# Perceiver block: cross-attention, causal self-attention and low-rank-corrected linear layer

A Trainium2 kernel in raw Bass, and a series of changes to it. Each change is traced through the code, then its result is given.

The kernel streams 98 context tiles through SBUF rings in 49 steps of two tiles. The PE forms scores, ACT takes exponentials, the vector engine normalizes, GpSimd forms the low halves of the split rows, and the PE accumulates the weighted rows in `bank[2]`. It then runs 16-head causal attention in four groups of four heads, a projection, and a linear layer with a low-rank correction, reusing the eight PSUM banks under several names. Each engine has its own instruction stream, and counted semaphores alone order them. `keep_warm` issues matmuls on a zero operand whose results nothing uses.

## The reference

~~~python
import numpy as np
import jax
import jax.numpy as jnp
def _softmax(x, axis=-1):
    return jax.nn.softmax(x, axis=axis)
def _gelu(x):
    return jax.nn.gelu(x, approximate=True)
def _silu(x):
    return jax.nn.silu(x)
def _sigmoid(x):
    return jax.nn.sigmoid(x)
def _layernorm(x, axis=-1, eps=1e-05):
    m = jnp.mean(x, axis=axis, keepdims=True)
    v = jnp.var(x, axis=axis, keepdims=True)
    return (x - m) / jnp.sqrt(v + eps)
def _scatter_add(tgt, idx, src, axis=0):
    return tgt.at[idx].add(src)
def _segment_sum(src, seg, n):
    return jax.ops.segment_sum(src, seg, n)
kernel_name = 'mk_perceiver_d1_seqx_r4_26162e'
def setup_inputs(seed: int=0):
    np.random.seed(seed)
    _w = jnp.asarray
    def _rec_inputs():
        import jax
        import jax.numpy as jnp
        _rk = jax.random.key(seed)
        x = 2.818e-05 + 1 * jax.random.normal(jax.random.fold_in(_rk, 1), (1, 128, 256), jnp.float32)
        _lenS = 128 - jax.random.randint(jax.random.fold_in(_rk, 7), (1,), 0, max(1, 128 // 4) + 1, jnp.int32)
        _lenS2 = 12544 - jax.random.randint(jax.random.fold_in(_rk, 8), (1,), 0, max(1, 12544 // 4) + 1, jnp.int32)
        _ctx_1024P = jax.random.normal(jax.random.fold_in(_rk, 11), (1, 16, 256), jnp.float32)
        _ctx_1024c = jax.random.dirichlet(jax.random.fold_in(_rk, 511), 0.3 * jnp.ones((16,), jnp.float32), (1, 12544))
        _ctx_1024t = jnp.einsum('bsk,bkd->bsd', _ctx_1024c, _ctx_1024P)
        _ctx_1024t = _ctx_1024t * jax.lax.rsqrt(jnp.mean(jnp.square(_ctx_1024t)) + 1e-12) * 0.953939
        ctx_1024 = -0.000392918 + 0.999932 * (_ctx_1024t + 0.3 * jax.random.normal(jax.random.fold_in(_rk, 611), (1, 12544, 256), jnp.float32))
        return (x, ctx_1024)
    x, ctx_1024 = _rec_inputs()
    def _L0_xattn_setup():
        import jax, jax.numpy as jnp
        import numpy as np
        key = jax.random.key(seed)
        k1, k2 = jax.random.split(key)
        B, S_ENC, S_DEC, D = (8, 512, 512, 256)
        enc_outputs = jax.random.normal(k1, (B, S_ENC, D), dtype=jnp.float32)
        dec_outputs = jax.random.normal(k2, (B, S_DEC, D), dtype=jnp.float32)
        return {'enc_outputs': enc_outputs, 'dec_outputs': dec_outputs}
    _L0_xattn_all = _L0_xattn_setup()
    _L0_xattn_in = {k: v for k, v in _L0_xattn_all.items() if k in ()}
    del _L0_xattn_all
    def _L0_attn_setup():
        import jax, jax.numpy as jnp
        import numpy as np
        import math
        N_HEAD = 16
        key = jax.random.key(seed)
        k1, k2, k3, k4, k5 = jax.random.split(key, 5)
        B, T, C = (8, 256, 256)
        scale = 0.02
        return {'x': jax.random.normal(k1, (B, T, C), dtype=jnp.float32), 'w_attn': jax.random.normal(k2, (C, 3 * C), dtype=jnp.float32) * scale, 'b_attn': jax.random.normal(k3, (3 * C,), dtype=jnp.float32) * scale, 'w_proj': jax.random.normal(k4, (C, C), dtype=jnp.float32) * scale, 'b_proj': jax.random.normal(k5, (C,), dtype=jnp.float32) * scale}
    _L0_attn_all = _L0_attn_setup()
    _L0_attn_in = {k: v for k, v in _L0_attn_all.items() if k in ('w_attn', 'b_attn', 'w_proj', 'b_proj')}
    del _L0_attn_all
    def _L0_ffn_setup():
        import jax, jax.numpy as jnp
        import numpy as np
        key = jax.random.key(seed)
        k1, k2, k3, k4, k5 = jax.random.split(key, 5)
        d_in, d_out, r = (256, 256, 32)
        x = jax.random.normal(k1, (8, 2048, d_in), dtype=jnp.float32)
        W = jax.random.normal(k2, (d_out, d_in), dtype=jnp.float32) * (1.0 / np.sqrt(d_in))
        b = jax.random.normal(k3, (d_out,), dtype=jnp.float32) * 0.01
        V_r = jax.random.normal(k4, (d_in, r), dtype=jnp.float32) * (1.0 / np.sqrt(d_in))
        C = jax.random.normal(k5, (d_out, r), dtype=jnp.float32) * (1.0 / np.sqrt(r))
        return {'x': x, 'W': W, 'b': b, 'V_r': V_r, 'C': C}
    _L0_ffn_all = _L0_ffn_setup()
    _L0_ffn_in = {k: v for k, v in _L0_ffn_all.items() if k in ('W', 'b', 'V_r', 'C')}
    del _L0_ffn_all
    return {'x': x, 'ctx_1024': ctx_1024, 'L0_attn_w_attn': _L0_attn_in['w_attn'], 'L0_attn_b_attn': _L0_attn_in['b_attn'], 'L0_attn_w_proj': _L0_attn_in['w_proj'], 'L0_attn_b_proj': _L0_attn_in['b_proj'], 'L0_ffn_W': _L0_ffn_in['W'], 'L0_ffn_b': _L0_ffn_in['b'], 'L0_ffn_V_r': _L0_ffn_in['V_r'], 'L0_ffn_C': _L0_ffn_in['C']}
def reference(x, ctx_1024, L0_attn_w_attn, L0_attn_b_attn, L0_attn_w_proj, L0_attn_b_proj, L0_ffn_W, L0_ffn_b, L0_ffn_V_r, L0_ffn_C):
    import jax
    import jax.numpy as jnp
    def _L0_xattn_ref(enc_outputs, dec_outputs):
        import jax, jax.numpy as jnp
        import numpy as np
        a_t = jnp.einsum('bed,btd->bet', enc_outputs, dec_outputs)
        a_t = jax.nn.softmax(a_t, axis=-1)
        c_t = jnp.einsum('bet,bed->btd', a_t, enc_outputs)
        return c_t
    def _L0_attn_ref(x, w_attn, b_attn, w_proj, b_proj):
        import jax, jax.numpy as jnp
        import numpy as np
        import math
        N_HEAD = 16
        B, T, C = x.shape
        H = N_HEAD
        hd = C // H
        qkv = jnp.einsum('btc,cd->btd', x, w_attn) + b_attn
        q, k, v = jnp.split(qkv, 3, axis=-1)
        def heads(t):
            return t.reshape(B, T, H, hd).transpose(0, 2, 1, 3)
        q, k, v = (heads(q), heads(k), heads(v))
        att = jnp.einsum('bhqd,bhkd->bhqk', q, k) * (1.0 / math.sqrt(hd))
        causal = jnp.tril(jnp.ones((T, T), dtype=bool))
        att = jnp.where(causal, att, jnp.float32(-jnp.inf))
        att = jax.nn.softmax(att, axis=-1)
        y = jnp.einsum('bhqk,bhkd->bhqd', att, v)
        y = y.transpose(0, 2, 1, 3).reshape(B, T, C)
        return jnp.einsum('btc,cd->btd', y, w_proj) + b_proj
    def _L0_ffn_ref(x, W, b, V_r, C):
        import jax, jax.numpy as jnp
        import numpy as np
        base = jnp.einsum('bsd,od->bso', x, W) + b
        correction = jnp.einsum('bsr,or->bso', jnp.einsum('bsd,dr->bsr', x, V_r), C)
        return base + correction
    x = x + _L0_xattn_ref(ctx_1024, _layernorm(x, axis=-1))
    x = x + _L0_attn_ref(_layernorm(x, axis=-1), L0_attn_w_attn, L0_attn_b_attn, L0_attn_w_proj, L0_attn_b_proj)
    x = x + _L0_ffn_ref(_layernorm(x, axis=-1), L0_ffn_W, L0_ffn_b, L0_ffn_V_r, L0_ffn_C)
    return x
_drawn_inputs = setup_inputs
def setup_inputs(seed=0):
    import zlib
    import numpy as np
    out = dict(_drawn_inputs(seed))
    spreads = {}
    factors = {'L0_attn_w_attn': 8.0,
     'L0_attn_b_attn': 8.0,
     'L0_attn_w_proj': 8.0,
     'L0_attn_b_proj': 61.369,
     'L0_ffn_W': 8.0,
     'L0_ffn_b': 64.0,
     'L0_ffn_V_r': 8.0,
     'L0_ffn_C': 8.0}
    for name, (base, spread) in spreads.items():
        noise = np.random.default_rng([zlib.crc32(name.encode()), seed]).standard_normal(out[name].shape)
        drawn = base * np.exp(spread * noise) if base else spread * noise
        out[name] = jnp.asarray(drawn.astype(out[name].dtype))
    for name, factor in factors.items():
        out[name] = (out[name] * factor).astype(out[name].dtype)
    return out
~~~

## The kernel

This version passes the check below.

~~~python
from contextlib import ExitStack
import concourse.bass as bass
from concourse import mybir
F32 = mybir.dt.float32
F32R = mybir.dt.float32r
BF16 = mybir.dt.bfloat16
ALU = mybir.AluOpType
ACT = mybir.ActivationFunctionType
AX_X = mybir.AxisListType.X
P = 128
NHEAD = 16
EPS = 1e-5
MASKED = -1e30
STEP = 2
UNROLL = 8
CHUNK = 4
RING = STEP * UNROLL
SLOTS = RING // CHUNK
LAG = 3
PEELED = 4
SPLITS = 4
def perceiver_kernel(nc, x, ctx_rows, ctx_cols, w_qk, b_qk, w_v, b_v, w_proj, b_proj,
                     w_ffn, b_ffn, v_r, c_t, out):
    T, D = x.shape
    DC = D // P
    TILES = ctx_rows.shape[1] // D
    STEPS = TILES // STEP
    LOADS = -(-TILES // CHUNK)
    HD = D // NHEAD
    GROUPS = 4
    HM = NHEAD // GROUPS
    def head_of(j, m):
        return (m // 2) * (NHEAD // DC) + 2 * j + m % 2
    R = v_r.shape[-1]
    HA = HD + 1
    SCALE = float(HD) ** -0.5
    assert T == P and TILES % STEP == 0 and RING % CHUNK == 0
    with ExitStack() as ctx:
        def sb(name, shape, dt=F32):
            return ctx.enter_context(nc.sbuf_tensor(name, shape, dt))
        def psum(name, shape):
            return ctx.enter_context(nc.psum_tensor(name, shape, F32))
        def sem(name):
            return ctx.enter_context(nc.semaphore(name))
        x0 = sb("x0", [P, D])
        x1 = sb("x1", [P, D])
        x2 = sb("x2", [P, D])
        x1_bias = sb("x1_bias", [P, D])
        x2_bias = sb("x2_bias", [P, D])
        x3 = sb("x3", [P, D])
        normed = sb("normed", [P, D])
        normed_t = sb("normed_t", [P, DC, P])
        query_t = sb("query_t", [P, DC, P])
        bn = sb("bn", [P, 6])
        mean_var = sb("mean_var", [P, 2])
        var_eps = sb("var_eps", [P, 1])
        zeros = sb("zeros", [P, P])
        minus_half = sb("minus_half", [P, 1])
        rstd = sb("rstd", [P, 1])
        rows_ring = sb("rows_ring", [P, RING, D])
        cols_ring = sb("cols_ring", [P, RING, DC, P])
        neg_max = sb("neg_max", [P, 2, STEP])
        exps = sb("exps", [P, 2, STEP, P])
        sums = sb("sums", [P, 2, STEP])
        inv_sums = sb("inv_sums", [P, 2, STEP])
        probs = sb("probs", [P, SPLITS, STEP, 2, P], F32R)
        rows_split = sb("rows_split", [P, SPLITS, STEP, 2, D], F32R)
        ident = sb("ident", [P, P])
        ident_bf = sb("ident_bf", [P, P], BF16)
        mask = sb("mask", [P, P], BF16)
        warm = sb("warm", [P, 512], BF16)
        ones = sb("ones", [1, P])
        in_head = sb("in_head", [P, P // HD])
        parity = sb("parity", [P, 2])
        wqk_sb = sb("wqk_sb", [P, DC, 2 * DC, P])
        bqk_sb = sb("bqk_sb", [P, 2 * DC])
        wv_sb = sb("wv_sb", [P, DC, D])
        bv_sb = sb("bv_sb", [1, D])
        wproj_sb = sb("wproj_sb", [P, DC, D])
        bproj_sb = sb("bproj_sb", [P, D])
        wffn_sb = sb("wffn_sb", [P, DC, D])
        bffn_sb = sb("bffn_sb", [P, D])
        vr_sb = sb("vr_sb", [P, DC, R])
        ct_sb = sb("ct_sb", [R, D])
        q_t = sb("q_t", [P, DC, P])
        k_t = sb("k_t", [P, DC, 2, P])
        v_ones = sb("v_ones", [P, NHEAD, HA])
        head_max = sb("head_max", [P, GROUPS, HM])
        shifted = sb("shifted", [P, GROUPS, HM, P])
        head_exp = sb("head_exp", [P, GROUPS, HM, P])
        head_exp_t = sb("head_exp_t", [P, GROUPS, HM, P])
        head_inv = sb("head_inv", [P, NHEAD])
        y = sb("y", [P, NHEAD, HD])
        y_t = sb("y_t", [P, DC, P])
        low_t = sb("low_t", [R, P])
        bank = [psum(f"bank{i}", [P, 512]) for i in range(8)]
        scores = [bank[0], bank[1]]
        weighted = bank[2]
        turn = bank[5]
        head_scores = [bank[0], bank[1], bank[3], bank[4]]
        q_ps, k_ps, v_ps = bank[7], [bank[6], bank[5]], bank[2]
        exp_t_ps = [bank[7], bank[6], bank[5], bank[0]]
        y_ps = bank[2]
        proj_ps, low_ps, ffn_ps = bank[3], bank[0], bank[4]
        x_landed = sem("x_landed")
        warm_ready = sem("warm_ready")
        rows_landed = [sem(f"rows_landed{i}") for i in range(SLOTS)]
        cols_landed = [sem(f"cols_landed{i}") for i in range(SLOTS)]
        weights_landed = sem("weights_landed")
        consts_ready = sem("consts_ready")
        pool_step = sem("pool_step")
        dve_step = sem("dve_step")
        stats_ready = sem("stats_ready")
        rstd_ready = sem("rstd_ready")
        normed_ready = sem("normed_ready")
        turned = sem("turned")
        turn_copied = sem("turn_copied")
        scores_ready = sem("scores_ready")
        max_ready = sem("max_ready")
        exps_ready = sem("exps_ready")
        probs_high = sem("probs_high")
        probs_ready = sem("probs_ready")
        rows_high = sem("rows_high")
        rows_ready = sem("rows_ready")
        summed = sem("summed")
        x1_ready = sem("x1_ready")
        x1_bias_ready = sem("x1_bias_ready")
        x2_ready = sem("x2_ready")
        x2_bias_ready = sem("x2_bias_ready")
        q_ready = sem("q_ready")
        k_ready = sem("k_ready")
        v_ready = sem("v_ready")
        q_copied = sem("q_copied")
        k_copied = sem("k_copied")
        parity_ready = sem("parity_ready")
        v_copied = sem("v_copied")
        head_scores_ready = sem("head_scores_ready")
        head_max_ready = sem("head_max_ready")
        shifted_ready = sem("shifted_ready")
        head_exp_ready = sem("head_exp_ready")
        exp_turned = sem("exp_turned")
        exp_t_copied = [sem(f"exp_t_copied{j}") for j in range(GROUPS)]
        y_summed = sem("y_summed")
        y_ready = sem("y_ready")
        y_turned = sem("y_turned")
        y_t_copied = sem("y_t_copied")
        proj_ready = sem("proj_ready")
        low_ready = sem("low_ready")
        low_copied = sem("low_copied")
        ffn_ready = sem("ffn_ready")
        x3_ready = sem("x3_ready")
        out_stored = sem("out_stored")
        weights = [(wqk_sb, w_qk), (bqk_sb, b_qk), (wv_sb, w_v), (bv_sb, b_v),
                   (wproj_sb, w_proj), (bproj_sb, b_proj.to_broadcast([P, D])), (wffn_sb, w_ffn), (bffn_sb, b_ffn.to_broadcast([P, D])),
                   (vr_sb, v_r), (ct_sb, c_t)]
        NCONSTS = 8
        WARM_START, WARM_X, WARM_NORM1, WARM_HEADS, WARM_Y, WARM_NORM2 = 4, 2, 10, 0, 1, 4
        block = ctx.enter_context(nc.Block())
        LOOPS = (STEPS - PEELED) // UNROLL
        def pipeline(eng, step):
            for s in range(PEELED):
                step(s, s)
            with eng.Fori(0, LOOPS) as i:
                for k in range(UNROLL):
                    step((PEELED + k) % UNROLL, UNROLL * i + (PEELED + k))
            for s in range(PEELED + LOOPS * UNROLL, STEPS + LAG):
                step(s % UNROLL, s)
        @block.sync
        def _(sp):
            sp.dma_start(x0[:], x).then_inc(x_landed, 16)
            def load(slot, first, count, used):
                ring = slice(slot * CHUNK, slot * CHUNK + count)
                if used is not None:
                    sp.wait_ge(scores_ready, used)
                sp.dma_start(cols_ring[:, ring].rearrange("p t c e -> p (t c e)"),
                             ctx_cols[:, bass.ds(first * D, count * D)]).then_inc(cols_landed[slot], 16)
                if used is not None:
                    sp.wait_ge(rows_ready, used)
                sp.dma_start(rows_ring[:, ring].rearrange("p t d -> p (t d)"),
                             ctx_rows[:, bass.ds(first * D, count * D)]).then_inc(rows_landed[slot], 16)
            for n in range(SLOTS):
                load(n, n * CHUNK, CHUNK, None)
            full = TILES // CHUNK // SLOTS
            with sp.Fori(1, full) as i:
                for slot in range(SLOTS):
                    load(slot, i * RING + slot * CHUNK, CHUNK,
                         i * UNROLL + (slot * CHUNK // STEP - UNROLL + CHUNK // STEP))
            for n in range(full * SLOTS, LOADS):
                load(n % SLOTS, n * CHUNK, min(CHUNK, TILES - n * CHUNK), (n - SLOTS + 1) * CHUNK // STEP)
            for dst, src in weights:
                sp.dma_start(dst[:], src).then_inc(weights_landed, 16)
            sp.wait_ge(x3_ready, 1)
            sp.dma_start(out, x3[:]).then_inc(out_stored, 16)
            sp.wait_ge(out_stored, 16)
        @block.gpsimd
        def _(pool):
            pool.memset(ident[:], 0.0).then_inc(pool_step, 1)
            pool.memset(ident_bf[:], 0.0).then_inc(pool_step, 1)
            pool.memset(mask[:], 0.0).then_inc(pool_step, 1)
            pool.memset(in_head[:], 1.0).then_inc(pool_step, 1)
            pool.memset(minus_half[:], -0.5).then_inc(consts_ready, 1)
            pool.memset(ones[:], 1.0).then_inc(consts_ready, 1)
            pool.memset(zeros[:], 0.0).then_inc(consts_ready, 1)
            pool.memset(v_ones[:], 1.0).then_inc(consts_ready, 1)
            pool.wait_ge(pool_step, 4)
            pool.affine_select(out=ident[:], in_=ident[:], compare_op=ALU.not_equal, fill=1.0, base=0,
                               pattern=[[-1, P]], channel_multiplier=1).then_inc(consts_ready, 1)
            pool.affine_select(out=ident_bf[:], in_=ident_bf[:], compare_op=ALU.not_equal, fill=1.0, base=0,
                               pattern=[[-1, P]], channel_multiplier=1).then_inc(consts_ready, 1)
            pool.affine_select(out=mask[:], in_=mask[:], compare_op=ALU.is_ge, fill=MASKED, base=0,
                               pattern=[[-1, P]], channel_multiplier=1).then_inc(consts_ready, 1)
            pool.affine_select(out=in_head[:], in_=in_head[:], compare_op=ALU.is_ge, fill=0.0, base=0,
                               pattern=[[-HD, P // HD]], channel_multiplier=1).then_inc(pool_step, 1)
            pool.wait_ge(pool_step, 5)
            pool.affine_select(out=in_head[:], in_=in_head[:], compare_op=ALU.is_ge, fill=0.0, base=HD - 1,
                               pattern=[[HD, P // HD]], channel_multiplier=-1).then_inc(consts_ready, 1)
            pool.wait_ge(consts_ready, NCONSTS)
            def inverse_std(n):
                pool.wait_ge(stats_ready, n + 1)
                pool.tensor_tensor(rstd[:], var_eps[:], minus_half[:], ALU.pow).then_inc(rstd_ready, 1)
            def step(k, s):
                if isinstance(s, int) and s >= STEPS:
                    return
                b = k % SPLITS
                pool.wait_ge(rows_high, s + 1)
                pool.tensor_tensor(rows_split[:, b, :, 1, :], rows_ring[:, k * STEP:(k + 1) * STEP, :],
                                   rows_split[:, b, :, 0, :].bitcast(F32), ALU.subtract).then_inc(rows_ready, 1)
            inverse_std(0)
            pipeline(pool, step)
            inverse_std(1)
            pool.wait_ge(x1_ready, 1)
            pool.wait_ge(weights_landed, 16 * len(weights))
            pool.tensor_tensor(x1_bias[:], x1[:], bproj_sb[:], ALU.add).then_inc(x1_bias_ready, 1)
            inverse_std(2)
            pool.wait_ge(x2_ready, 1)
            pool.tensor_tensor(x2_bias[:], x2[:], bffn_sb[:], ALU.add).then_inc(x2_bias_ready, 1)
        @block.tensor
        def _(pe):
            def turn_normed(n):
                pe.wait_ge(normed_ready, n + 1)
                for c in range(DC):
                    last = pe.transpose(turn[:, c * P:(c + 1) * P], normed[:, c * P:(c + 1) * P], ident[:])
                last.then_inc(turned, 1)
            def step(k, s):
                static = isinstance(s, int)
                if not static or s < STEPS:
                    if k % (CHUNK // STEP) == 0:
                        slot = k * STEP // CHUNK
                        pe.wait_ge(cols_landed[slot], 16 * (s // UNROLL + 1) if static
                                   else 2 * s + (16 - 2 * k))
                    if not static or s >= 2:
                        pe.wait_ge(exps_ready, s - 1)
                    for t in range(STEP):
                        for c in range(DC):
                            last = pe.matmul(scores[k % 2][:, t * P:(t + 1) * P],
                                             cols_ring[:, k * STEP + t, c, :], query_t[:, c, :],
                                             start=(c == 0), stop=(c == DC - 1))
                    last.then_inc(scores_ready, 1)
                if not static or s >= LAG:
                    b = k - LAG
                    pe.wait_ge(probs_ready, s - LAG + 1)
                    pe.wait_ge(rows_ready, s - LAG + 1)
                    for t in range(STEP):
                        pe.matmul(weighted[:], probs[:, b % SPLITS, t, 0, :],
                                  rows_split[:, b % SPLITS, t].rearrange("p i d -> p (i d)"),
                                  start=False, stop=False, skip_group_check=True)
                        last = pe.matmul(weighted[:, 0:D], probs[:, b % SPLITS, t, 1, :],
                                         rows_split[:, b % SPLITS, t, 0, :], start=False,
                                         stop=(static and s == STEPS + LAG - 1 and t == STEP - 1),
                                         skip_group_check=True)
                    last.then_inc(summed, 1)
            def keep_warm(count, into=turn):
                for _ in range(count):
                    pe.matmul(into[:], warm[:, 0:P], warm[:], start=True, stop=True)
            def mask_scores(j):
                pe.matmul(head_scores[j][:], ident_bf[:], mask[:].unsqueeze(1).to_broadcast([P, HM, P]),
                          start=True, stop=False, skip_group_check=True)
            pe.wait_ge(warm_ready, 1)
            keep_warm(WARM_START)
            pe.wait_ge(consts_ready, NCONSTS)
            mask_scores(2)
            mask_scores(3)
            keep_warm(WARM_X)
            turn_normed(0)
            pe.matmul(weighted[:, 0:D], ident[:], x0[:], start=True, stop=False, skip_group_check=True)
            pe.matmul(weighted[:, D:2 * D], zeros[:], x0[:], start=False, stop=False, skip_group_check=True)
            pe.wait_ge(turn_copied, 1)
            pipeline(pe, step)
            pe.wait_ge(exps_ready, STEPS)
            mask_scores(0)
            mask_scores(1)
            pe.wait_ge(weights_landed, 16 * len(weights))
            pe.wait_ge(x1_ready, 1)
            pe.matmul(v_ps[:, 0:D], ones[:], bv_sb[:], start=True, stop=False, skip_group_check=True)
            keep_warm(WARM_NORM1)
            turn_normed(1)
            pe.wait_ge(turn_copied, 2)
            for n in range(2 * DC):
                ps = q_ps[:, n * P:(n + 1) * P] if n < DC else k_ps[n - DC][:, 0:P]
                for c in range(DC):
                    last = pe.matmul(ps, wqk_sb[:, c, n, :], normed_t[:, c, :], start=(c == 0), stop=(c == DC - 1))
                if n == DC - 1:
                    last.then_inc(q_ready, 1)
                elif n >= DC:
                    last.then_inc(k_ready, 1)
            for c in range(DC):
                last = pe.matmul(v_ps[:, 0:D], normed_t[:, c, :], wv_sb[:, c, :], start=False,
                                 stop=(c == DC - 1), skip_group_check=True)
            last.then_inc(v_ready, 1)
            pe.wait_ge(q_copied, 1)
            pe.wait_ge(k_copied, 1)
            for j in range(GROUPS):
                rows = slice(32 * j, 32 * j + 32)
                for m in range(HM):
                    last = pe.matmul(head_scores[j][:, m * P:(m + 1) * P], q_t[rows, m // 2, :],
                                     k_t[rows, m // 2, m % 2, :], start=False, stop=True, skip_group_check=True)
                last.then_inc(head_scores_ready, 1)
            def weigh_values(j):
                pe.wait_ge(exp_t_copied[j], 1)
                if j == 0:
                    pe.wait_ge(v_copied, 1)
                for m in range(HM):
                    h = head_of(j, m)
                    last = pe.matmul(y_ps[:, h * HA:(h + 1) * HA], head_exp_t[:, j, m, :], v_ones[:, h, :],
                                     start=True, stop=True, skip_group_check=True)
                last.then_inc(y_summed, 1)
            for j in range(GROUPS):
                pe.wait_ge(head_exp_ready, j + 1)
                for m in range(HM):
                    last = pe.transpose(exp_t_ps[j][:, m * P:(m + 1) * P], head_exp[:, j, m, :], ident[:])
                last.then_inc(exp_turned, 1)
                keep_warm(WARM_HEADS)
                if j >= 1:
                    weigh_values(j - 1)
                    if j < GROUPS - 1:
                        keep_warm(WARM_HEADS)
            weigh_values(GROUPS - 1)
            keep_warm(WARM_Y)
            pe.wait_ge(y_ready, 1)
            for c in range(DC):
                last = pe.transpose(turn[:, c * P:(c + 1) * P],
                                    y[:].rearrange("p h d -> p (h d)")[:, c * P:(c + 1) * P], ident[:])
            last.then_inc(y_turned, 1)
            pe.wait_ge(y_t_copied, 1)
            for c in range(DC):
                last = pe.matmul(proj_ps[:, 0:D], y_t[:, c, :], wproj_sb[:, c, :], start=(c == 0),
                                 stop=(c == DC - 1))
            last.then_inc(proj_ready, 1)
            keep_warm(WARM_NORM2)
            turn_normed(2)
            pe.wait_ge(turn_copied, 3)
            for c in range(DC):
                last = pe.matmul(low_ps[0:R, 0:P], vr_sb[:, c, :], normed_t[:, c, :], start=(c == 0),
                                 stop=(c == DC - 1))
            last.then_inc(low_ready, 1)
            for c in range(DC):
                pe.matmul(ffn_ps[:, 0:D], normed_t[:, c, :], wffn_sb[:, c, :], start=(c == 0), stop=False)
            pe.wait_ge(low_copied, 1)
            pe.matmul(ffn_ps[:, 0:D], low_t[:], ct_sb[:], start=False, stop=True).then_inc(ffn_ready, 1)
        @block.scalar
        def _(act):
            def exp_step(k, s):
                static = isinstance(s, int)
                if static and s >= STEPS:
                    return
                if k % (CHUNK // STEP) == 0:
                    slot = k * STEP // CHUNK
                    act.wait_ge(rows_landed[slot], 16 * (s // UNROLL + 1) if static else 2 * s + (16 - 2 * k))
                if not static or s >= SPLITS:
                    act.wait_ge(summed, s - (SPLITS - 1))
                act.copy(rows_split[:, k % SPLITS, :, 0, :], rows_ring[:, k * STEP:(k + 1) * STEP, :])\
                   .then_inc(rows_high, 1)
                b = k % 2
                act.wait_ge(max_ready, s + 1)
                if not static or s >= 2:
                    act.wait_ge(probs_ready, s - 1)
                for t in range(STEP):
                    last = act.activation(exps[:, b, t, :], scores[b][:, t * P:(t + 1) * P], ACT.Exp,
                                          bias=neg_max[:, b, t:t + 1], accum_out=sums[:, b, t:t + 1])
                last.then_inc(exps_ready, 1)
            pipeline(act, exp_step)
            act.wait_ge(weights_landed, 16 * len(weights))
            act.wait_ge(q_ready, 1)
            for c in range(DC):
                last = act.activation(q_t[:, c, :], q_ps[:, c * P:(c + 1) * P], ACT.Identity, bias=bqk_sb[:, c:c + 1])
            last.then_inc(q_copied, 1)
            def copy_exp_t(j):
                act.wait_ge(exp_turned, j + 1)
                act.copy(head_exp_t[:, j].rearrange("p m q -> p (m q)"), exp_t_ps[j][:])\
                   .then_inc(exp_t_copied[j], 1)
            for j in range(GROUPS):
                if j % 2 == 0:
                    act.wait_ge(head_max_ready, j // 2 + 1)
                    for m in range(HM):
                        last = act.activation(head_exp[:, j, m, :], head_scores[j][:, m * P:(m + 1) * P], ACT.Exp,
                                              bias=head_max[:, j, m:m + 1], scale=SCALE)
                    last.then_inc(head_exp_ready, 1)
                else:
                    act.wait_ge(shifted_ready, j // 2 + 1)
                    act.activation(head_exp[:, j], shifted[:, j], ACT.Exp, scale=SCALE).then_inc(head_exp_ready, 1)
                if j == 0:
                    act.wait_ge(v_ready, 1)
                    act.copy(v_ones[:, :, 0:HD], v_ps[:, 0:D].rearrange("p (h d) -> p h d", h=NHEAD)).then_inc(v_copied, 1)
                if j == 2:
                    copy_exp_t(1)
            copy_exp_t(3)
            act.wait_ge(low_ready, 1)
            act.copy(low_t[:], low_ps[0:R, 0:P]).then_inc(low_copied, 1)
        @block.vector
        def _(dve):
            link_count = [0]
            def link(ins):
                link_count[0] += 1
                ins.then_inc(dve_step, 1)
                dve.wait_ge(dve_step, link_count[0])
            def layer_norm(n, src):
                link(dve.bn_stats(bn[:], src[:]))
                link(dve.bn_aggr(mean_var[:], bn[:]))
                dve.tensor_scalar(var_eps[:], mean_var[:, 1:2], EPS, None, ALU.add).then_inc(stats_ready, 1)
                if n == 2:
                    dve.tensor_scalar(normed[:], src[:], mean_var[:, 0:1], None, ALU.subtract).then_inc(normed_ready, 1)
                    return
                dve.wait_ge(rstd_ready, n + 1)
                dve.tensor_scalar(normed[:], src[:], mean_var[:, 0:1], rstd[:, 0:1], ALU.subtract, ALU.mult)\
                   .then_inc(normed_ready, 1)
            def copy_turn(n, dst):
                dve.wait_ge(turned, n + 1)
                dve.tensor_copy(dst[:].rearrange("p c t -> p (c t)"), turn[:, 0:D]).then_inc(turn_copied, 1)
            dve.memset(warm[:], 0.0).then_inc(warm_ready, 1)
            dve.wait_ge(x_landed, 16)
            layer_norm(0, x0)
            copy_turn(0, query_t)
            links_before = link_count[0]
            def step(k, s):
                static = isinstance(s, int)
                normalizes = (not static or s >= 1) and not (static and s > STEPS)
                if normalizes:
                    b, pb = (k - 1) % 2, (k - 1) % SPLITS
                    dve.wait_ge(exps_ready, s)
                    dve.reciprocal(inv_sums[:, b, :], sums[:, b, :]).then_inc(dve_step, 1)
                if not static or s < STEPS:
                    dve.wait_ge(scores_ready, s + 1)
                    dve.tensor_reduce(neg_max[:, k % 2, :],
                                      scores[k % 2][:, 0:STEP * P].rearrange("p (t q) -> p t q", q=P),
                                      AX_X, ALU.max, negate=True).then_inc(max_ready, 1)
                if normalizes:
                    if not static or s > SPLITS:
                        dve.wait_ge(summed, s - SPLITS)
                    dve.wait_ge(dve_step, s + links_before)
                    for t in range(STEP):
                        dve.tensor_scalar(probs[:, pb, t, 0, :], exps[:, b, t, :], inv_sums[:, b, t:t + 1],
                                          None, ALU.mult).then_inc(probs_high, 1)
                    for t in range(STEP):
                        dve.wait_ge(probs_high, STEP * s - (STEP - 1 - t))
                        last = dve.scalar_tensor_tensor(probs[:, pb, t, 1, :], exps[:, b, t, :],
                                                        inv_sums[:, b, t:t + 1], probs[:, pb, t, 0, :].bitcast(F32),
                                                        ALU.mult, ALU.subtract)
                    last.then_inc(probs_ready, 1)
            pipeline(dve, step)
            link_count[0] += STEPS
            dve.wait_ge(consts_ready, NCONSTS)
            dve.tensor_reduce(parity[:], in_head[:].rearrange("p (h e) -> p e h", e=2), AX_X, ALU.add)\
               .then_inc(parity_ready, 1)
            dve.wait_ge(weights_landed, 16 * len(weights))
            dve.wait_ge(summed, STEPS)
            link(dve.tensor_copy(x0[:], weighted[:, D:2 * D]))
            dve.tensor_tensor(x1[:], weighted[:, 0:D], x0[:], ALU.add).then_inc(x1_ready, 1)
            dve.wait_ge(x1_ready, 1)
            layer_norm(1, x1)
            copy_turn(1, normed_t)
            dve.wait_ge(parity_ready, 1)
            for c in range(DC):
                dve.wait_ge(k_ready, c + 1)
                for e in range(2):
                    last = dve.tensor_scalar(k_t[:, c, e, :], k_ps[c][:, 0:P], bqk_sb[:, DC + c:DC + c + 1],
                                             parity[:, e:e + 1], ALU.add, ALU.mult)
            last.then_inc(k_copied, 1)
            def copy_exp_t(j):
                dve.wait_ge(exp_turned, j + 1)
                dve.tensor_copy(head_exp_t[:, j].rearrange("p m q -> p (m q)"), exp_t_ps[j][:])\
                   .then_inc(exp_t_copied[j], 1)
            for j in range(GROUPS):
                dve.wait_ge(head_scores_ready, j + 1)
                s_view = head_scores[j][:].rearrange("p (m k) -> p m k", k=P)
                if j % 2 == 0:
                    link(dve.tensor_reduce(head_max[:, j, :], s_view, AX_X, ALU.max, negate=True))
                    dve.tensor_scalar(head_max[:, j, :], head_max[:, j, :], SCALE, None, ALU.mult)\
                       .then_inc(head_max_ready, 1)
                else:
                    link(dve.tensor_reduce(head_max[:, j, :], s_view, AX_X, ALU.max))
                    dve.tensor_tensor(shifted[:, j], s_view,
                                      head_max[:, j, :].unsqueeze(2).to_broadcast([P, HM, P]),
                                      ALU.subtract).then_inc(shifted_ready, 1)
                    if j == 1:
                        copy_exp_t(0)
            copy_exp_t(2)
            dve.wait_ge(y_summed, GROUPS)
            y_view = y_ps[:, 0:NHEAD * HA].rearrange("p (h a) -> p h a", a=HA)
            link(dve.reciprocal(head_inv[:], y_view[:, :, HD]))
            dve.tensor_tensor(y[:], y_view[:, :, 0:HD], head_inv[:].unsqueeze(2).to_broadcast([P, NHEAD, HD]),
                              ALU.mult).then_inc(y_ready, 1)
            dve.wait_ge(y_turned, 1)
            dve.tensor_copy(y_t[:].rearrange("p c t -> p (c t)"), turn[:, 0:D]).then_inc(y_t_copied, 1)
            dve.wait_ge(proj_ready, 1)
            dve.wait_ge(x1_bias_ready, 1)
            dve.tensor_tensor(x2[:], proj_ps[:, 0:D], x1_bias[:], ALU.add).then_inc(x2_ready, 1)
            dve.wait_ge(x2_ready, 1)
            layer_norm(2, x2)
            copy_turn(2, normed_t)
            dve.wait_ge(ffn_ready, 1)
            dve.wait_ge(x2_bias_ready, 1)
            dve.wait_ge(rstd_ready, 3)
            dve.scalar_tensor_tensor(x3[:], ffn_ps[:, 0:D], rstd[:, 0:1], x2_bias[:], ALU.mult, ALU.add)\
               .then_inc(x3_ready, 1)
def kernel(**inputs):
    import numpy as np
    import concourse.bacc as bacc
    from concourse import mybir as mb
    from concourse.bass_utils import run_bass_kernel_spmd
    x = np.asarray(inputs["x"])[0]
    context = np.asarray(inputs["ctx_1024"])[0]
    w_attn = np.asarray(inputs["L0_attn_w_attn"])
    b_attn = np.asarray(inputs["L0_attn_b_attn"])
    D = x.shape[1]
    DC, TILES = D // P, context.shape[0] // P
    def chunked(w):
        return np.ascontiguousarray(w.reshape(-1, P, w.shape[-1]).transpose(1, 0, 2))
    tiles = context.reshape(TILES, P, DC, P)
    arrays = {
        "x": x,
        "ctx_rows": tiles.transpose(1, 0, 2, 3).reshape(P, TILES * D),
        "ctx_cols": tiles.transpose(3, 0, 2, 1).reshape(P, TILES * D),
        "w_qk": chunked(w_attn[:, 0:2 * D]).reshape(P, DC, 2 * DC, P),
        "b_qk": b_attn[0:2 * D].reshape(2 * DC, P).T,
        "w_v": chunked(w_attn[:, 2 * D:]),
        "b_v": b_attn[None, 2 * D:],
        "w_proj": chunked(np.asarray(inputs["L0_attn_w_proj"])),
        "b_proj": np.asarray(inputs["L0_attn_b_proj"])[None],
        "w_ffn": chunked(np.asarray(inputs["L0_ffn_W"]).T),
        "b_ffn": np.asarray(inputs["L0_ffn_b"])[None],
        "v_r": chunked(np.asarray(inputs["L0_ffn_V_r"])),
        "c_t": np.asarray(inputs["L0_ffn_C"]).T,
    }
    arrays = {f"{name}_dram": np.ascontiguousarray(a) for name, a in arrays.items()}
    nc = bacc.Bacc("TRN2", target_bir_lowering=False, num_devices=1)
    args = [nc.dram_tensor(name, a.shape, mb.dt.from_np(a.dtype), kind="ExternalInput").ap()
            for name, a in arrays.items()]
    out = nc.dram_tensor("out_dram", x.shape, mb.dt.from_np(x.dtype), kind="ExternalOutput").ap()
    perceiver_kernel(nc, *args, out)
    result = run_bass_kernel_spmd(nc, [arrays], core_ids=[0])
    return result.results[0]["out_dram"][None]
~~~

## The check

Each version is built for the chip and then run in the instruction-level simulator with its race detector on. The run must end, and the outputs must be finite and agree with the reference within bounds. A version can fail by a data race (a PSUM bank conflict among them), a semaphore race, a deadlock, NaN or inf, wrong values, a read of memory that it has not written, or a refusal by the build. The simulator fills memory that was never written with NaN and refuses most reads of bytes that still belong to an earlier tile.

## Change 1, to the kernel above

~~~diff
--- before.py
+++ after.py
@@ -154,7 +154,7 @@
                    (wproj_sb, w_proj), (bproj_sb, b_proj.to_broadcast([P, D])), (wffn_sb, w_ffn), (bffn_sb, b_ffn.to_broadcast([P, D])),
                    (vr_sb, v_r), (ct_sb, c_t)]
         NCONSTS = 8
-        WARM_START, WARM_X, WARM_NORM1, WARM_HEADS, WARM_Y, WARM_NORM2 = 4, 2, 10, 0, 1, 4
+        WARM_START, WARM_X, WARM_NORM1, WARM_HEADS, WARM_Y, WARM_NORM2 = 4, 2, 10, 2, 1, 4
         block = ctx.enter_context(nc.Block())
         LOOPS = (STEPS - PEELED) // UNROLL
         def pipeline(eng, step):
@@ -269,9 +269,9 @@
                                          stop=(static and s == STEPS + LAG - 1 and t == STEP - 1),
                                          skip_group_check=True)
                     last.then_inc(summed, 1)
-            def keep_warm(count, into=turn):
+            def keep_warm(count, into=turn[:]):
                 for _ in range(count):
-                    pe.matmul(into[:], warm[:, 0:P], warm[:], start=True, stop=True)
+                    pe.matmul(into, warm[:, 0:P], warm[:, 0:into.shape[-1]], start=True, stop=True)
             def mask_scores(j):
                 pe.matmul(head_scores[j][:], ident_bf[:], mask[:].unsqueeze(1).to_broadcast([P, HM, P]),
                           start=True, stop=False, skip_group_check=True)
@@ -317,8 +317,6 @@
                 last.then_inc(head_scores_ready, 1)
             def weigh_values(j):
                 pe.wait_ge(exp_t_copied[j], 1)
-                if j == 0:
-                    pe.wait_ge(v_copied, 1)
                 for m in range(HM):
                     h = head_of(j, m)
                     last = pe.matmul(y_ps[:, h * HA:(h + 1) * HA], head_exp_t[:, j, m, :], v_ones[:, h, :],
@@ -329,11 +327,11 @@
                 for m in range(HM):
                     last = pe.transpose(exp_t_ps[j][:, m * P:(m + 1) * P], head_exp[:, j, m, :], ident[:])
                 last.then_inc(exp_turned, 1)
-                keep_warm(WARM_HEADS)
+                keep_warm(WARM_HEADS, y_ps[:, NHEAD * HA:])
                 if j >= 1:
                     weigh_values(j - 1)
                     if j < GROUPS - 1:
-                        keep_warm(WARM_HEADS)
+                        keep_warm(WARM_HEADS, y_ps[:, NHEAD * HA:])
             weigh_values(GROUPS - 1)
             keep_warm(WARM_Y)
             pe.wait_ge(y_ready, 1)
@@ -384,6 +382,8 @@
             for c in range(DC):
                 last = act.activation(q_t[:, c, :], q_ps[:, c * P:(c + 1) * P], ACT.Identity, bias=bqk_sb[:, c:c + 1])
             last.then_inc(q_copied, 1)
+            act.wait_ge(v_ready, 1)
+            act.copy(v_ones[:, :, 0:HD], v_ps[:, 0:D].rearrange("p (h d) -> p h d", h=NHEAD)).then_inc(v_copied, 1)
             def copy_exp_t(j):
                 act.wait_ge(exp_turned, j + 1)
                 act.copy(head_exp_t[:, j].rearrange("p m q -> p (m q)"), exp_t_ps[j][:])\
@@ -398,9 +398,6 @@
                 else:
                     act.wait_ge(shifted_ready, j // 2 + 1)
                     act.activation(head_exp[:, j], shifted[:, j], ACT.Exp, scale=SCALE).then_inc(head_exp_ready, 1)
-                if j == 0:
-                    act.wait_ge(v_ready, 1)
-                    act.copy(v_ones[:, :, 0:HD], v_ps[:, 0:D].rearrange("p (h d) -> p h d", h=NHEAD)).then_inc(v_copied, 1)
                 if j == 2:
                     copy_exp_t(1)
             copy_exp_t(3)
~~~

The change sets `WARM_HEADS` to 2, points those matmuls at the columns of `y_ps` past `NHEAD * HA`, moves the `v_ones` copy ahead of the head exponentials and drops the PE's wait on `v_copied`. Two things are to be checked: whether `head_exp_ready` orders the copy's read of `v_ps` before the first warm-up write, and whether `v_ones` is complete when `weigh_values(0)` reads it.

`v_ps` and `y_ps` are both `bank[2]`. ACT now waits for `v_ready`, copies `v_ps[:, 0:D]` into `v_ones`, and then enters the head loop, where the fourth Exp of `j == 0` carries the first `head_exp_ready` increment. The PE raises `v_ready` before it waits on `q_copied` or `k_copied`, so the earlier copy blocks nothing. The first warm-up matmul into `y_ps` stands behind `pe.wait_ge(head_exp_ready, j + 1)` at `j == 0`. The Trainium skill, "PSUM — Partial Sum Buffer", gives ScalarE a strict FIFO queue and has attached increments fire at completion. A count of 1 therefore covers the copy's read.

`weigh_values(0)` runs at `j == 1`, after the PE has seen `head_exp_ready` at 2, so the copied columns of `v_ones` are in place. Column `HD` holds the 1.0 of the memset counted in `consts_ready`, which the PE awaited at 8 long before. The value products fill columns 0 to 271 and the warm-ups 272 to 511. Every one uses `start=True`, so no sum depends on the cleared bits.

Verdict: it passes the check.

Result: the version passed the check.

## Change 2, to the kernel above

~~~diff
--- before.py
+++ after.py
@@ -486,13 +486,13 @@
                     link(dve.tensor_reduce(head_max[:, j, :], s_view, AX_X, ALU.max, negate=True))
                     dve.tensor_scalar(head_max[:, j, :], head_max[:, j, :], SCALE, None, ALU.mult)\
                        .then_inc(head_max_ready, 1)
+                    if j == 2:
+                        copy_exp_t(0)
                 else:
                     link(dve.tensor_reduce(head_max[:, j, :], s_view, AX_X, ALU.max))
                     dve.tensor_tensor(shifted[:, j], s_view,
                                       head_max[:, j, :].unsqueeze(2).to_broadcast([P, HM, P]),
                                       ALU.subtract).then_inc(shifted_ready, 1)
-                    if j == 1:
-                        copy_exp_t(0)
             copy_exp_t(2)
             dve.wait_ge(y_summed, GROUPS)
             y_view = y_ps[:, 0:NHEAD * HA].rearrange("p (h a) -> p h a", a=HA)
~~~

The change moves the vector engine's `copy_exp_t(0)` from the end of iteration `j == 1` to the end of iteration `j == 2`. Two things are to be checked: whether the waits on `exp_turned`, `exp_t_copied[0]`, `head_max_ready` and `head_exp_ready` still form no cycle, and whether `exp_t_ps[0]` keeps its transposes until the later copy has read them.

The moved `copy_exp_t(0)` waits for `exp_turned` at 1. The PE supplies that at `j == 0` once `head_exp_ready` is 1, which needs `head_max_ready` at 1 from the vector engine's own first iteration. The vector engine reaches the copy after its third reduction, and `head_scores_ready` at 3 is already due, because the PE issues all four score groups before its transpose loop. While the PE sits in `weigh_values(0)` on `exp_t_copied[0]`, it has already issued the transposes of `j == 0` and `j == 1`. ACT needs `head_max_ready` at 2, raised just before the copy, and `exp_turned` at 2 for `copy_exp_t(1)`. No wait leads back to the copy, so there is no cycle.

`exp_t_ps[0]` is `bank[7]`. Its earlier use, `q_ps`, ended with `q_copied`, which the PE awaited. After the transposes of `j == 0` the PE writes `bank[6]`, `bank[5]`, `bank[0]` and `bank[2]` in the loop, and `bank[2]`, `bank[5]`, `bank[3]`, `bank[0]` and `bank[4]` afterwards. Nothing writes `bank[7]` again, and `weigh_values(0)` still waits for the copied tile.

Verdict: it passes the check.

Result: the version passed the check.

## Change 3, on top of change 1

~~~diff
--- before.py
+++ after.py
@@ -154,7 +154,7 @@
                    (wproj_sb, w_proj), (bproj_sb, b_proj.to_broadcast([P, D])), (wffn_sb, w_ffn), (bffn_sb, b_ffn.to_broadcast([P, D])),
                    (vr_sb, v_r), (ct_sb, c_t)]
         NCONSTS = 8
-        WARM_START, WARM_X, WARM_NORM1, WARM_HEADS, WARM_Y, WARM_NORM2 = 4, 2, 10, 2, 1, 4
+        WARM_START, WARM_X, WARM_NORM1, WARM_HEADS, WARM_Y, WARM_NORM2 = 4, 2, 10, 0, 1, 4
         block = ctx.enter_context(nc.Block())
         LOOPS = (STEPS - PEELED) // UNROLL
         def pipeline(eng, step):
@@ -309,6 +309,7 @@
             last.then_inc(v_ready, 1)
             pe.wait_ge(q_copied, 1)
             pe.wait_ge(k_copied, 1)
+            pe.wait_ge(v_copied, 1)
             for j in range(GROUPS):
                 rows = slice(32 * j, 32 * j + 32)
                 for m in range(HM):
~~~

The change sets `WARM_HEADS` back to 0 and makes the PE wait on `v_copied` before the head-score matmuls. Two things are to be checked: whether ACT can reach the increment of `v_copied` without anything the PE issues after that wait, and whether the wait orders the `v_ones` copy before both the reads of `v_ones` and the writes of `y_ps` in `weigh_values`.

ACT's path to `v_copied` holds three waits after its pipeline: `weights_landed` at 160, `q_ready` at 1 and `v_ready` at 1. The PE attaches `q_ready` to the last projection matmul of `n == 1` and `v_ready` to the last `wv_sb` matmul. Both stand ahead of `pe.wait_ge(q_copied, 1)`, `pe.wait_ge(k_copied, 1)` and the new `pe.wait_ge(v_copied, 1)`. ACT takes no head-loop wait before its copy, so `head_max_ready`, which needs the score matmuls behind the new wait, is not involved. The increment arrives without help from later PE work.

`v_copied` is attached to the copy itself, so a count of 1 means that `v_ps` has been read and columns 0 to 15 of every head in `v_ones` have been written. Column 16 keeps the memset's 1.0, covered by `consts_ready` at 8. The PE passes this wait before the score matmuls, hence before every `weigh_values` call. Each read of `v_ones` and each write of `y_ps`, which shares `bank[2]` with `v_ps`, follows the copy. With `WARM_HEADS` at 0 the head loop adds no other write to that bank.

Verdict: it passes the check.

Result: the version passed the check.

## Change 4, on top of change 2

~~~diff
--- before.py
+++ after.py
@@ -154,7 +154,7 @@
                    (wproj_sb, w_proj), (bproj_sb, b_proj.to_broadcast([P, D])), (wffn_sb, w_ffn), (bffn_sb, b_ffn.to_broadcast([P, D])),
                    (vr_sb, v_r), (ct_sb, c_t)]
         NCONSTS = 8
-        WARM_START, WARM_X, WARM_NORM1, WARM_HEADS, WARM_Y, WARM_NORM2 = 4, 2, 10, 0, 1, 4
+        WARM_START, WARM_X, WARM_NORM1, WARM_HEADS, WARM_Y, WARM_NORM2 = 4, 2, 10, 2, 1, 4
         block = ctx.enter_context(nc.Block())
         LOOPS = (STEPS - PEELED) // UNROLL
         def pipeline(eng, step):
~~~

The change raises `WARM_HEADS` from 0 to 2, so each `keep_warm(WARM_HEADS)` call in the head loop issues two matmuls into the default `turn`. Two things are to be checked: whether `k_ps[1]` has been read before the first of these writes to `bank[5]`, and whether the transposes in `exp_t_ps[2]` stay intact until `copy_exp_t(2)` has read them.

`k_ps[1]` and `turn` are both `bank[5]`. The vector engine reads `k_ps[1]` in the two `tensor_scalar` calls of `c == 1`, and the second one carries `k_copied`. The PE passes `pe.wait_ge(k_copied, 1)` before the score matmuls, so the warm-ups of `j == 0` come after those reads.

`exp_t_ps[2]` is also `bank[5]`. At `j == 2` four transposes fill it and the last brings `exp_turned` to 3. With no wait in between, two warm-up matmuls write all 512 columns of `turn`; two more follow `weigh_values(1)`, and two more follow the transposes of `j == 3`. Only `weigh_values(2)` then waits for `exp_t_copied[2]`. The waits passed on the way are `exp_t_copied[1]`, from ACT, and `head_exp_ready` at 4, which rests on a `shifted_ready` that the vector engine raises before `copy_exp_t(2)`.

That copy waits for `exp_turned` at 3, so six PE writes are unordered against its read of `bank[5]`. `warm` is zero and `start=True` overwrites, so the exponentials of group 2 can be lost as well.

Verdict: it fails with a data race.

Result: the version failed with a data race.

~~~text
PsumBankConflict: PSUM bank conflict (core 0): DVE READ(bank5) and the earlier PE WRITE(bank5) both use PSUM bank 5, partitions 0-31, and nothing orders them: the earlier instruction is PE instruction #481 and engine DVE is only synchronized with PE instructions through #467. Two engines may not access one 2048-byte PSUM bank within the same 32-partition quadrant at the same time, reads included and whether or not their bytes overlap (here partitions 0-127 on PE and 0-127 on DVE): the bank is one single-ported RAM per partition and the hardware does not arbitrate. On trn2 the NEFF runs to completion and NRT reports TRAINIUM_NC_ERROR_TYPE_PSUM_COLLISION (NRT_EXEC_COMPLETED_WITH_ERR, code 1004), a colliding read can return corrupted data and a colliding Activation or DVE write is mostly dropped; measured for every pairing of a PE write, an Activation read or write and a DVE read or write in one block, clean across quadrants and across banks. Order the two with a semaphore wait, or put them on different banks. (neuron-cc's scheduler fences such pairs, in a pass concourse does not run; Tile serializes the accesses to each PSUM bank.)
[cut]
~~~

## Change 5, on top of change 2

~~~diff
--- before.py
+++ after.py
@@ -154,7 +154,7 @@
                    (wproj_sb, w_proj), (bproj_sb, b_proj.to_broadcast([P, D])), (wffn_sb, w_ffn), (bffn_sb, b_ffn.to_broadcast([P, D])),
                    (vr_sb, v_r), (ct_sb, c_t)]
         NCONSTS = 8
-        WARM_START, WARM_X, WARM_NORM1, WARM_HEADS, WARM_Y, WARM_NORM2 = 4, 2, 10, 0, 1, 4
+        WARM_START, WARM_X, WARM_NORM1, WARM_HEADS, WARM_Y, WARM_NORM2 = 4, 2, 10, 1, 1, 4
         block = ctx.enter_context(nc.Block())
         LOOPS = (STEPS - PEELED) // UNROLL
         def pipeline(eng, step):
~~~

The change raises `WARM_HEADS` from 0 to 1, so each `keep_warm(WARM_HEADS)` call in the head loop issues one matmul into the default `turn`. Two things are to be checked: whether nothing overwrites `exp_t_ps[2]` between its transposes and the read by `copy_exp_t(2)`, and whether the vector engine has finished with `k_ps[1]` before the first warm-up write to `bank[5]`.

`exp_t_ps = [bank[7], bank[6], bank[5], bank[0]]` gives group 2 the same bank as `turn = bank[5]`. The fourth transpose of `j == 2` raises `exp_turned` to 3, and the vector engine's `copy_exp_t(2)` asks for exactly that count. The PE's next instruction is a warm-up matmul with `start=True` over all 512 columns of `turn`, with no wait before it. A second one follows `weigh_values(1)` and a third follows the transposes of `j == 3`. The PE first waits for `exp_t_copied[2]` inside `weigh_values(2)`, behind all three. So three writes to `bank[5]` are free to run while the vector engine reads it. They also replace the transposed exponentials with products of the zero tile `warm`.

`k_ps[1]` is the earlier user of `bank[5]`. Its last reader is the `tensor_scalar` of `c == 1`, `e == 1`, which increments `k_copied`, and the PE awaits that before the score matmuls. That read is finished before the head loop begins. The copy of group 2 is the access left unordered, and it races with the PE.

Verdict: it fails with a data race.

Result: the version failed with a data race.

~~~text
PsumBankConflict: PSUM bank conflict (core 0): DVE READ(bank5) and the earlier PE WRITE(bank5) both use PSUM bank 5, partitions 0-31, and nothing orders them: the earlier instruction is PE instruction #475 and engine DVE is only synchronized with PE instructions through #464. Two engines may not access one 2048-byte PSUM bank within the same 32-partition quadrant at the same time, reads included and whether or not their bytes overlap (here partitions 0-127 on PE and 0-127 on DVE): the bank is one single-ported RAM per partition and the hardware does not arbitrate. On trn2 the NEFF runs to completion and NRT reports TRAINIUM_NC_ERROR_TYPE_PSUM_COLLISION (NRT_EXEC_COMPLETED_WITH_ERR, code 1004), a colliding read can return corrupted data and a colliding Activation or DVE write is mostly dropped; measured for every pairing of a PE write, an Activation read or write and a DVE read or write in one block, clean across quadrants and across banks. Order the two with a semaphore wait, or put them on different banks. (neuron-cc's scheduler fences such pairs, in a pass concourse does not run; Tile serializes the accesses to each PSUM bank.)
[cut]
~~~

## Change 6, on top of change 2

~~~diff
--- before.py
+++ after.py
@@ -154,7 +154,7 @@
                    (wproj_sb, w_proj), (bproj_sb, b_proj.to_broadcast([P, D])), (wffn_sb, w_ffn), (bffn_sb, b_ffn.to_broadcast([P, D])),
                    (vr_sb, v_r), (ct_sb, c_t)]
         NCONSTS = 8
-        WARM_START, WARM_X, WARM_NORM1, WARM_HEADS, WARM_Y, WARM_NORM2 = 4, 2, 10, 0, 1, 4
+        WARM_START, WARM_X, WARM_NORM1, WARM_HEADS, WARM_Y, WARM_NORM2 = 4, 2, 10, 3, 1, 4
         block = ctx.enter_context(nc.Block())
         LOOPS = (STEPS - PEELED) // UNROLL
         def pipeline(eng, step):
~~~

The change raises `WARM_HEADS` from 0 to 3, so each `keep_warm(WARM_HEADS)` call in the head loop issues three matmuls into the default `turn`. Two things are to be checked: whether the warm-up writes at `j == 2` and `j == 3` leave `exp_t_ps[2]` intact for `copy_exp_t(2)`, and whether those at `j == 0` come after the last read of `k_ps[1]`.

The fourth transpose of `j == 2` completes `exp_t_ps[2]`, which is `bank[5]`, and raises `exp_turned` to 3. `copy_exp_t(2)` on the vector engine waits for that count and then reads all 512 columns. `turn` is `bank[5]` too. Directly behind the transposes the PE issues three warm-up matmuls into `turn[:]`, then three after `weigh_values(1)`, then three after the transposes of `j == 3`. The next wait that concerns this bank is `exp_t_copied[2]` in `weigh_values(2)`, after all nine. The wait on `head_exp_ready` at 4 does not help: the vector engine raises the `shifted_ready` behind it before it starts the copy. Nine writes and the read are unordered on one bank and the same partitions. The writes also put zeros from `warm` over the exponentials.

The warm-ups of `j == 0` meet `bank[5]` as the former `k_ps[1]`. The last `tensor_scalar` on it carries `k_copied`, and the PE awaits that count before the score matmuls, so those reads are over. The race is at `copy_exp_t(2)`.

Verdict: it fails with a data race.

Result: the version failed with a data race.

~~~text
PsumBankConflict: PSUM bank conflict (core 0): DVE READ(bank5) and the earlier PE WRITE(bank5) both use PSUM bank 5, partitions 0-31, and nothing orders them: the earlier instruction is PE instruction #485 and engine DVE is only synchronized with PE instructions through #470. Two engines may not access one 2048-byte PSUM bank within the same 32-partition quadrant at the same time, reads included and whether or not their bytes overlap (here partitions 0-127 on PE and 0-127 on DVE): the bank is one single-ported RAM per partition and the hardware does not arbitrate. On trn2 the NEFF runs to completion and NRT reports TRAINIUM_NC_ERROR_TYPE_PSUM_COLLISION (NRT_EXEC_COMPLETED_WITH_ERR, code 1004), a colliding read can return corrupted data and a colliding Activation or DVE write is mostly dropped; measured for every pairing of a PE write, an Activation read or write and a DVE read or write in one block, clean across quadrants and across banks. Order the two with a semaphore wait, or put them on different banks. (neuron-cc's scheduler fences such pairs, in a pass concourse does not run; Tile serializes the accesses to each PSUM bank.)
[cut]
~~~

## Change 7, on top of change 1

~~~diff
--- before.py
+++ after.py
@@ -309,6 +309,7 @@
             last.then_inc(v_ready, 1)
             pe.wait_ge(q_copied, 1)
             pe.wait_ge(k_copied, 1)
+            pe.wait_ge(v_copied, 1)
             for j in range(GROUPS):
                 rows = slice(32 * j, 32 * j + 32)
                 for m in range(HM):
@@ -317,6 +318,8 @@
                 last.then_inc(head_scores_ready, 1)
             def weigh_values(j):
                 pe.wait_ge(exp_t_copied[j], 1)
+                if j == 0:
+                    pe.wait_ge(v_copied, 1)
                 for m in range(HM):
                     h = head_of(j, m)
                     last = pe.matmul(y_ps[:, h * HA:(h + 1) * HA], head_exp_t[:, j, m, :], v_ones[:, h, :],
~~~

The change adds two PE waits on `v_copied`, one before the head-score matmuls and one in `weigh_values` when `j == 0`, while `WARM_HEADS` stays 2. Two things are to be checked: whether `v_copied` is incremented without depending on work the PE issues after the first wait, and whether ACT's read of `v_ps` is ordered before every warm-up write to `y_ps`.

ACT increments `v_copied` once, on the copy of `v_ps` that stands before its head loop. The waits between its pipeline and that copy are `weights_landed`, `q_ready` and `v_ready`. The PE attaches `q_ready` and `v_ready` to matmuls that precede `pe.wait_ge(q_copied, 1)`, so neither depends on the new line before the score matmuls. `k_copied` needs `k_ready`, parity and the landed weights, also available by then. The PE passes the first wait, and the second wait in `weigh_values(0)` asks for the same count of 1. The semaphore stays at 1, so that wait is already met.

The copy reads columns 0 to 255 of `bank[2]`. Six head-loop calls with `WARM_HEADS` at 2 issue 12 matmuls into columns 272 to 511 of the same bank, and all of them come after the first wait in PE order. The increment is attached to the copy, so the read has finished before any of them. The products in `weigh_values` use columns 0 to 271 with `start=True, stop=True`, and need no bits that the warm-ups clear.

Verdict: it passes the check.

Result: the version passed the check.
